# A change to a kernel

A Trainium2 kernel in raw Bass. Each change is traced through the code before it is run; then its result is given, and at the end why.

## The inputs

From the reference program:

~~~python
kernel_name = 'mk_adaln_ffn_d2_seqx_r4_058f0b'
~~~

The reference program's inputs, by name, type and shape:

~~~text
x: float32 [32, 64, 1024]
itok_B_0_7: int32 [32]
itok_B_78_3631: int32 [32]
L0_cond_W: float32 [1024, 1024]
L0_cond_Wr: float32 [8, 1024]
L0_cond_A: float32 [8, 16, 1024]
L0_cond_B: float32 [8, 1024, 16]
L0_ffn_Wq: float32 [64, 1024]
L0_ffn_Wr: float32 [48, 64]
L0_ffn_aux_keys: float32 [256, 64]
L0_ffn_aux_values: float32 [256, 1024]
L0_ffn_Wvd: float32 [64, 1024]
L0_ffn_Wvu: float32 [1024, 64]
L0_ffn_Wu1: float32 [256, 1024]
L0_ffn_bu1: float32 [256]
L0_ffn_Wu2: float32 [1, 256]
L0_ffn_bu2: float32 [1]
L0_ffn_gate_w1: float32 []
L0_ffn_gate_bias: float32 []
L0_ffn_log_rel: float32 [256]
L1_cond_log_dt: float32 [64]
L1_cond_C: float32 [64, 64, 2]
L1_cond_log_A_real: float32 [64, 64]
L1_cond_A_imag: float32 [64, 64]
L1_cond_D: float32 [64]
L1_ffn_c1_w: float32 [16, 1024]
L1_ffn_c2_w: float32 [3584, 16]
L1_ffn_w1: float32 [3584, 1024]
L1_ffn_w2t: float32 [3584, 1024]
~~~

## The kernel

This version passes the check below. Parts that the changes do not touch are left out, as marked.

~~~python
from contextlib import ExitStack
import numpy as np
import concourse.bass as bass
from concourse import mybir
F32 = mybir.dt.float32
F16 = mybir.dt.float16
I32 = mybir.dt.int32
ALU = mybir.AluOpType
ACT = mybir.ActivationFunctionType
AX_X = mybir.AxisListType.X
P = 128
B, H, L = 32, 64, 1024
TOK = B * H
KT = L // P
GT = 512
NG = TOK // GT
TPG = GT // P
BPT = P // H
HPG = H // NG
NE, RK = 8, 16
BOT, RD, NS = 64, 48, 256
UH = 256
SN = 64
TA, TB = 32, 32
RANK, INTER, BLK = 16, 3584, 64
IT = INTER // P
CI = 4
# ... lines 28 to 31 left out
STEP = 2
NT = TOK // P
SPC = NT // STEP
ST = STEP * P
# ... lines 36 to 39 left out
S_W = 64.0
S_R = 16.0
TWO_PI = 6.283185
LN2_HI, LN2_LO = 0.693359375, -2.12194440e-4
MAGIC = 12582912.0
# ... lines 45 to 69 left out
    def take(self, shape, dt=F32, parts=P):
        n = int(np.prod(shape))
        words = n if dt != F16 else (n + 1) // 2
        words = (words + 7) // 8 * 8
        ap = self.region[0:parts, self.at:self.at + words]
        if dt != F32:
            ap = ap.bitcast(dt)
        ap = ap[:, 0:n]
        self.at += words
        assert self.at <= self.words, (self.at, self.words)
        if len(shape) == 2:
            ap = ap.rearrange("p (a b) -> p a b", a=shape[0])
        elif len(shape) == 3:
            ap = ap.rearrange("p (a b c) -> p a b c", a=shape[0], b=shape[1])
        return ap
def build(nc, xT, WT, WrT, AT, BT, WqT, Wr, Wr2T, keysT, valuesT, WvdT, WvuT, Wu1T, packed, Dh, c1P, c2T, w1L, w2, ids,
          lens, out):
    with ExitStack() as ctx:
        def sem(name):
            return ctx.enter_context(nc.semaphore(name))
        OUT = ctx.enter_context(nc.sbuf_tensor("OUT", [P, KT, TOK], F32))
        XF = ctx.enter_context(nc.sbuf_tensor("XF", [P, KT * TOK], F32))
        WORDS = 20440
        AR = ctx.enter_context(nc.sbuf_tensor("AR", [P, WORDS], F32))
        PS = ctx.enter_context(nc.psum_tensor("PS", [P, 8, 512], F32))
# ... lines 95 to 100 left out
        assert xr.at == KT * TOK
        xr = Arena(XF, KT * TOK)
        fsp = [xr.take([KT, TOK], F16) for _ in range(2)]
        a = Arena(AR, WORDS)
        cst = a.take([K_N])
        lrel = cst[:, K_REL:K_REL + NS]
# ... lines 107 to 111 left out
        z_all = AR[:, z_at:z_at + TOK]
        zsp = stage[0].bitcast(F16).rearrange("p (g t) -> p g t", g=NG)
# ... lines 114 to 117 left out
        Qsp = [a.take([KT, BOT + 1], F16) for _ in range(2)]
        Rsp = [a.take([KT, NE], F16) for _ in range(2)]
        h32 = a.take([2, GT])
        sq = a.take([GT])
        acc = a.take([GT])
        ones = sq[:, 0:P]
        gl = a.take([2, GT])
        Gx, gTs = gl[:, 0, :], gl[:, 1, :]
        hg32 = a.take([GT])
        kf = hg32[0:TA, :].rearrange("p (h b) -> p h b", h=HPG)
        hgsp = [a.take([GT], F16) for _ in range(2)]
        ksp = [a.take([HPG, TB], F16, TA) for _ in range(2)]
        qT = a.take([GT])
        MK = a.take([2 * NS])
        AV = a.take([2, 2 * BOT])
        SA = a.take([2 * NS])
        tm = a.take([NS])
# ... lines 135 to 139 left out
        st = a.take([3, TOK // P])
        seall = a.take([TOK // P])
        nm = a.take([2])
        v8 = a.take([8])
        gate = a.take([12, NT])
# ... lines 145 to 151 stand in the diff
        wvu32 = c.take([L])
        wvu = [c.take([L], F16) for _ in range(2)]
        ident = cst[:, C_ID:C_ID + P]
        diag = [x.rearrange("p (t c) -> p t c", t=TPG) for x in (gl[:, 0, :], gl[:, 1, :], MK, SA)]
# ... lines 156 to 160 left out
        t_ = [small[:, 6 + i, :] for i in range(9)]
# ... lines 162 to 167 left out
        a1s = f.take([TOK], F16, C1R)
        c2s = f.take([INTER], F16, C1R)
        mk_at = f.at
        mtok = [f.take([2, CI * P], F16) for _ in range(2)]
        mk = f.take([2, CI * P], F16)
        fst = [f.take([512]) for _ in range(2)]
# ... lines 174 to 180 stand in the diff
        id32 = f2.take([P])
# ... lines 182 to 188 stand in the diff
        f2.at = m_at
        y32 = f2.take([2, KT * 2 * B])
        f2.at = mk_at
        ymask = f2.take([KT, 2 * B])
# ... lines 193 to 201 left out
        s_pre = sem("prep_product")
        s_prev = sem("prep_evacuated")
# ... lines 204 to 210 left out
        s_gTs = sem("gates_turned_in_sbuf")
# ... lines 212 to 226 left out
        s_e = sem("attention_exp_done")
        s_st = sem("token_sums_ready")
        s_str = sem("token_sums_read")
        s_rexp = sem("state_exp_small")
# ... lines 231 to 235 left out
        s_kc = sem("taps_split")
# ... lines 237 to 239 left out
        s_pool = sem("pool_step")
# ... lines 241 to 265 left out
        s_aux = sem("memory_out_ready")
        s_x1 = sem("x1_ready")
# ... lines 268 to 277 left out
        s_fhi = sem("ffn_weight_hi_made")
        s_flo = sem("ffn_weight_lo_made")
# ... lines 280 to 286 left out
        s_nk = sem("tile_counts_made")
# ... lines 288 to 293 left out
        START = 4
        from_start = [s_str, s_scr, s_hev, s_kc, s_gl, s_oadd, s_sq, s_x1, s_y, s_yh, s_yl, s_a1l, s_oa, s_o, s_e]
        pieces = [
            (Rsp[0], Rsp[1], WrT.rearrange("(k p) e -> p k e", p=P), [KT, NE], S_R),
            (Asp[0], Asp[1], AT.rearrange("(k p) e -> p k e", p=P), [KT, P], S_W),
        ]
        wt = WT.rearrange("(k p) o -> k p o", p=P)
        pieces += [(Wsp[0][:, k, :], Wsp[1][:, k, :], wt[k], [L], S_W) for k in range(KT)]
        pieces += [
            (Bsp[0], Bsp[1], BT, [L], S_W),
            (Qsp[0][:, :, 0:BOT], Qsp[1][:, :, 0:BOT], WqT.rearrange("(k p) e -> p k e", p=P), [KT, BOT], 1.0),
        ]
        u1v = Wu1T.rearrange("(k p) e -> p k e", p=P)
        pieces += [(U1[0][:, 4 * i:4 * i + 4, :], U1[1][:, 4 * i:4 * i + 4, :], u1v[:, 4 * i:4 * i + 4, :], [4, UH], 1.0)
                   for i in range(2)]
        NPC = len(pieces)
        N_A = 2
# ... lines 311 to 316 stand in the diff
            return BANK0[o] if is_first else 2 + o % 2
        def staged(n, shape):
            s = stage[n % 4][:, 0:int(np.prod(shape))]
            return s.rearrange("p (a b) -> p a b", a=shape[0]) if len(shape) == 2 else s
        def head_of(x, h, n):
            v = x.rearrange("p k (b h) -> p k h b", h=H)
            return v[:, :, bass.ds(h, n), :] if n > 1 else v[:, :, bass.ds(h, 1), :].rearrange("p k c b -> p k (c b)")
        def tok(g):
            return bass.ds(g * GT, GT)
        idv = ids.rearrange("(t c) -> c t", c=BPT)
        small_loads = [(cst, packed), (Dall[TA - 1:TA, :], Dh)]
        small_loads += [(ids_i[H * i:H * i + H, :], idv[i].partition_broadcast(H)) for i in range(BPT)]
        vT = OUT[:, :, (NG - 1) * GT:(NG - 1) * GT + NS]
        spare = OUT[:, :, NG * GT - NS:NG * GT]
# ... lines 331 to 336 stand in the diff
                         WvdT.rearrange("(k p) e -> p k e", p=P)[:, 4 * i:4 * i + 4, :]) for i in range(2)]
        NSF = len(small_loads)
        w1v = w1L.rearrange("t p c -> (t p) c")
        def w1_source(pair, q):
            return w1v[bass.ds(pair * P, P), q * 512:q * 512 + 512]
        def w2_source(it, half):
            return w2[bass.ds(it * P, P), half * 512:half * 512 + 512]
        def as4(x):
            return x.rearrange("p (k i) -> p k i", k=4)
        N_C1, N_W1, N_C2, N_W2 = 2, 2 + 2 * CI, 2 + 2 * CI + 8, 2 + 2 * CI + 8 + 6
# ... lines 347 to 369 left out
        def w1_flat(part):
            return w1r[part].rearrange("p a b c -> p (a b c)")
        def ring_slot(part, ring, at):
            flat = w1_flat(part) if ring == 1 else w2r[part].rearrange("p a b -> p (a b)")
            return flat[:, at:at + 512]
        POOL_DEN, POOL_HALF = 31, 34
        PREV = 5
        KST_FIRST, KST_GROUP = 32, 32 * HPG
        def tap_rows(i, g, hh):
            src = kp[i][bass.ds(g * HPG + hh, 1), 0:L]
            return bass.AP(tensor=src.tensor, offset=src.offset, ap=[[TB, TA], [1, TB]])
        block = ctx.enter_context(nc.Block())
        @block.sync
        def _(sp):
            xv = xT.rearrange("(k p) t -> p k t", p=P)
            ov = out.rearrange("(k p) t -> p k t", p=P)
            for n, (hi, lo, src, shape, _) in enumerate(pieces):
                if n == N_A:
                    for k in range(0, KT, 2):
                        sp.dma_start(OUT[:, k:k + 2, 0:GT], xv[:, k:k + 2, 0:GT]).then_inc(s_xp[k // 2], 16)
# ... lines 390 to 393 left out
                if n == N_A + 3:
                    for dst, fold_src in small_loads[NSM:]:
                        sp.dma_start(dst, fold_src, allow_slow_non_contiguous=True).then_inc(s_fold, 16)
# ... lines 397 to 399 left out
            sp.wait_ge(s_pre, 3)
            sp.wait_ge(s_prev, PREV)
            with sp.Fori(0, NG - 1) as g:
                sp.wait_ge(s_xh, XP + g)
                sp.dma_start(OUT[:, :, tok(g + 1)], xv[:, :, tok(g + 1)]).then_inc(s_x, 16)
                sp.wait_ge(s_kc, START + 2 * g + 2)
# ... lines 406 to 408 left out
            sp.wait_ge(s_u, 2 * NG)
            for i in range(2):
                sp.dma_start(wvu32[BOT * i:BOT * i + BOT, :], WvuT).then_inc(s_wvu, 16)
            sp.wait_ge(s_kc, START + 2 * NG)
            for i in range(2):
                for hh in range(HPG):
                    sp.dma_start(tap_rows(i, NG - 1, hh), ksp[i][:, hh, :]).then_inc(s_kst, 16)
            sp.wait_ge(s_aux, KT * NG)
            sp.dma_start(len_i, lens.partition_broadcast(P)).then_inc(s_lenl, 16)
            sp.dma_start(posF, packed[:, C_POS:C_POS + KT], allow_slow_non_contiguous=True).then_inc(s_lenl, 16)
            sp.dma_start(id32, packed[:, C_ID:C_ID + P], allow_slow_non_contiguous=True).then_inc(s_lenl, 16)
            sp.wait_ge(s_kst, 32 + 32 * HPG * NG)
# ... lines 421 to 425 left out
            def piece(n, par, dst, src, first=False):
                if not first:
                    sp.wait_ge(s_fhi, n - 1)
                    sp.wait_ge(s_flo, n - 1)
                sp.dma_start(dst, src).then_inc(s_fst[par], 16)
# ... lines 431 to 441 left out
            def w1_piece(q, par):
                src = w1L[0:1, 0:P, 0:512]
                at = (q // 2) * (P * KT * PAIR) + (2 * (q % 2) + par) * 512
                src = bass.AP(tensor=src.tensor, offset=src.offset + at, ap=[[KT * PAIR, P], [1, 512]])
                piece(N_C1 + 2 * q + par, par, fst[par], src)
            def c2_piece(q, par):
                piece(N_W1 + 2 * (q - 4) + par, par, fst[par][0:C1R, 0:CPC],
                      c2T[:, bass.ds((2 * (q - 4) + par) * CPC, CPC)])
            with sp.Fori(0, 4) as q:
                heads(q, w1_piece)
            with sp.Fori(4, 7) as q:
# ... lines 453 to 463 left out
            with sp.Fori(0, NC - BODY, BODY) as s:
# ... lines 465 to 468 left out
            for j in range(SPC):
                w = 4 if j < SPC - 1 else 2
                for o in range(0, KT, w):
                    sp.wait_ge(s_oa, START + OP * (SPC * (NC - 1) + j) + (o + w) // 2)
                    sp.dma_start(ov[:, o:o + w, j * ST:j * ST + ST], OUT[:, o:o + w, j * ST:j * ST + ST]).then_inc(s_out, 16)
                    stores += 1
            sp.wait_ge(s_out, 16 * stores)
        @block.tensor
        def _(pe):
            def mm3(dst, lhs, rhs, k, n, more=False):
                (lh, ll), (rh, rl) = lhs, rhs
# ... lines 480 to 485 stand in the diff
                for n in range(2):
                    for k in range(KT):
                        mm = pe.matmul(PS[:, 4, NS + BOT * n:NS + BOT * n + BOT], vT[:, k, n * P:n * P + P], vdT[k],
# ... lines 489 to 497 stand in the diff
                    if part:
                        pe.wait_ge(s_eTs, 2 * g + 1)
                    for t in range(2 * part, 2 * part + 2):
                        for n in range(2):
                            at = ((t % 2) * 2 + n) * P
                            mm = pe.transpose(PS[:, 6, at:at + P], e_g[:, t, n * P:n * P + P], ident)
                    mm.then_inc(s_eT, 1)
                    return
                pe.wait_ge(s_eTs, 2 * g + 2)
                for n in range(2):
                    mm = pe.matmul(PS[:, 7, :], AV[:, n, :], eT[:, n, :], start=(n == 0), stop=(n == 1))
                mm.then_inc(s_z, 1)
            def group(g, is_first=False):
                def x_split(k):
                    if is_first and k % 2 == 0:
                        pe.wait_ge(s_xh, k // 2 + 1)
                        pe.wait_ge(s_xl, k // 2 + 1)
                def base(o, ks=range(KT)):
                    for k in ks:
                        mm3(PS[:, h_bank(o, is_first), :], [w[:, k, o * P:o * P + P] for w in Wsp],
                            [x[:, k, :] for x in xsp], k, KT, more=True)
                def lora(o):
                    dst = PS[:, h_bank(o, is_first), :]
                    (bh, bl), (gh, gl_) = [w[:, o * P:o * P + P] for w in Bsp], hgsp
                    pe.matmul(dst, bh, gh, start=False, stop=False)
                    pe.matmul(dst, bh, gl_, start=False, stop=False)
                    pe.matmul(dst, bl, gh, start=False, stop=True).then_inc(s_base, 1)
# ... lines 525 to 539 left out
                    mm.then_inc(s_gT, 1)
                if is_first:
                    pe.wait_ge(s_shi, N_A)
                    pe.wait_ge(s_slo, N_A)
                    for k in range(KT):
# ... lines 545 to 550 stand in the diff
                        for o in range(WIDE):
# ... lines 552 to 565 stand in the diff
                        lora(o)
                else:
                    pe.wait_ge(s_xh, XP + g)
                    pe.wait_ge(s_xl, XP + g)
                    logits()
                    pe.wait_ge(s_scr, START + TPG * g)
                    down()
                    for o in range(KT):
# ... lines 574 to 583 left out
                        if o == 2:
                            pe.wait_ge(s_str, START + g)
                        if 2 <= o < 5:
                            read_memory(g - 1, o - 2)
                pe.wait_ge(s_one, 1)
                pe.wait_ge(s_kc, START + 2 * g)
                for k in range(KT):
                    pe.wait_ge(s_hh, KT * g + k + 1)
                    pe.wait_ge(s_hl, KT * g + k + 1)
                    mm = mm3(PS[0:BOT + 1, 5, :], [w[:, k, :] for w in Qsp], [x[:, k, :] for x in hsp], k, KT)
                mm.then_inc(s_q, 1)
                if not is_first:
                    pe.wait_ge(s_zc, g)
                for n in range(2):
                    for k in range(KT):
                        mm = mm3(PS[:, 6 + n, :], [w[:, k, n * P:n * P + P] for w in U1], [x[:, k, :] for x in hsp], k, KT)
                    mm.then_inc(s_u, 1)
                pe.wait_ge(s_qT, g + 1)
                def scores(t):
# ... lines 603 to 608 stand in the diff
                for h in range(HPG):
                    mm = pe.matmul(PS[0:TA, 5, h * TB:h * TB + TB], ph[1][:, h, :], ph[0][:, h, :], start=True, stop=True)
                mm.then_inc(s_k, 1)
                pe.wait_ge(s_sq, START + 2 * KT * g + 2 * KT)
                pe.wait_ge(s_gl, START + 2 * g + 2)
                for t in range(TPG):
                    c = slice(t * P, t * P + P)
                    pe.matmul(PS[:, 6, t:t + 1], qT[0:BOT + 1, c], cst[0:BOT + 1, C_E64:C_E64 + 1], start=True, stop=True)
# ... lines 617 to 619 left out
                mm.then_inc(s_st, 1)
                scores(2)
                scores(3)
            group(0, is_first=True)
# ... lines 624 to 648 stand in the diff
            with pe.Fori(0, H // 8) as q:
                for i in range(8):
                    pair = i // 2
                    if i % 2 == 0:
# ... lines 653 to 655 left out
                    for d in range(KT):
                        dst = bank[:, d:KT, i % 2, :]
                        th, tl = [t[:, (KT - 1 - d) * P:(KT - d) * P] for t in toep[i % 4]]
                        uh, ul = [head_of(u[:, 0:KT - d, :], q * 8 + i, 1) for u in fsp]
                        pe.matmul(dst, th, uh, start=(d == 0), stop=False)
                        pe.matmul(dst, th, ul, start=False, stop=False)
                        mm = pe.matmul(dst, tl, uh, start=False, stop=(d == KT - 1))
                    mm.then_inc(s_cv, 1)
            pe.wait_ge(s_fhi, N_C1)
            pe.wait_ge(s_flo, N_C1)
            pe.wait_ge(s_yh, START + H // 2)
            pe.wait_ge(s_yl, START + H // 2)
            def rank_product(g):
                pe.wait_ge(s_a1l, START + g - 1)
                for k in range(KT):
                    mm = mm3(PS[0:C1R, 6 + g % 2, :], [w[:, k, :] for w in c1s], [y[:, k, g * GT:g * GT + GT] for y in fsp], k, KT)
# ... lines 672 to 679 stand in the diff
                T = STEP * j + t
                pe.matmul(PS[:, t, :], a1s[:, T * P:T * P + P], c2s[:, bass.ds(s * CI * P, CI * P)],
                          start=True, stop=True).then_inc(s_in, 1)
            def hidden(n, phase, j, t):
                if not first(n):
                    pe.wait_ge(s_m, STEP * n + t - 1)
                T, (a_, b_) = STEP * j + t, W1_SLOTS[phase]
                dst = PS[:, 2 + t, :]
                def operands(k):
                    if isinstance(k, int):
                        y = [x[:, k, T * P:T * P + P] for x in fsp]
                        return y, [w[:, a_:b_ + 1:b_ - a_, k, :] for w in w1r]
                    y = [x[:, bass.ds(k, 1), T * P:T * P + P].rearrange("p a b -> p (a b)") for x in fsp]
                    return y, [w[:, a_:b_ + 1:b_ - a_, bass.ds(k, 1), :].rearrange("p s a b -> p s (a b)") for w in w1r]
                (yh, yl), (wh, wl) = operands(0)
                pe.matmul(dst, yh, wh, start=True, stop=False)
                pe.matmul(dst, yh, wl, start=False, stop=False)
                with pe.Fori(1, tiles[T]) as k:
                    (kh, kl), (vh, vl) = operands(k)
                    pe.matmul(dst, kh, vh, start=False, stop=False)
                    pe.matmul(dst, kh, vl, start=False, stop=False)
                    pe.matmul(dst, kl, vh, start=False, stop=False)
                pe.matmul(dst, yl, wh, start=False, stop=True).then_inc(s_g1, 1)
            def turn(n, t):
                pe.wait_ge(s_mh, STEP * n + t + 1)
                pe.wait_ge(s_ml, STEP * n + t + 1)
                if not first(n):
                    pe.wait_ge(s_mTs, STEP * n + t - 1)
                for part in range(2):
                    for i in range(CI):
# ... lines 710 to 719 stand in the diff
                inter(0, 0, 0, t)
            for t in range(STEP):
                rank_product(2 + t)
                turn(0, t)
            pe.wait_ge(s_a1h, NG)
            pe.wait_ge(s_a1l, START + NG)
            def chunk(s, phase, last=False):
                for j in range(SPC):
# ... lines 728 to 731 left out
                    if more:
                        for t in range(STEP):
                            inter(n + 1, s + wrap, nj, t)
                    pe.wait_ge(s_mTs, STEP * n + STEP)
                    for o in range(KT):
                        if j == 0 and o in (0, KT // 2):
                            pe.wait_ge(s_fhi, N_W2 + PPC * s + (2 if o else 0))
                            pe.wait_ge(s_flo, N_W2 + PPC * s + (2 if o else 0))
                        if o % 2 == 0:
                            pe.wait_ge(s_oa, START + OP * n + o // 2 - 1)
                        dst = PS[:, 6 + o // 2 % 2, (o % 2) * ST:(o % 2) * ST + ST]
                        for k in range(CI):
                            r = (CI * phase + k) % RING
                            mm = mm3(dst, [w[:, r, o * P:o * P + P] for w in w2r], [msp[j % 2][:, part, k, :] for part in range(2)],
# ... lines 746 to 748 left out
                        if more and o < STEP:
                            if wrap and o == 0:
                                pe.wait_ge(s_fhi, N_W2 + PPC * s + 14)
                                pe.wait_ge(s_flo, N_W2 + PPC * s + 14)
                            hidden(n + 1, nphase, nj, o)
                        if more and o in (4, 5):
                            turn(n + 1, o - 4)
            with pe.Fori(0, NC - BODY, BODY) as s:
# ... lines 757 to 760 left out
        def _(act):
            act.wait_ge(s_pz, 2)
            for dst, src in small_loads[:NSM]:
                act.dma_start(dst, src, allow_slow_non_contiguous=True).then_inc(s_small, 16)
            def hi_piece(n):
                hi, _, _, shape, scale = pieces[n]
                act.wait_ge(s_stage[n % 4], 16 * (n // 4 + 1))
                act.activation(hi, staged(n, shape), ACT.Copy, scale=scale).then_inc(s_shi, 1)
            def folded():
                act.wait_ge(s_pre, 2)
                act.activation(fold_rk, PS[0:RD, 4, 0:NS], ACT.Copy).then_inc(s_prev, 1)
                act.activation(MK[0:BOT, NS:2 * NS], fold_keys, ACT.Copy, scale=BOT ** -0.5).then_inc(s_prev, 1)
                for i in range(2):
                    act.activation(AV[:, :, BOT * i:BOT * i + BOT], PS[:, 4, NS:NS + 2 * BOT].rearrange("p (n c) -> p n c", n=2),
                                   ACT.Copy).then_inc(s_prev, 1)
            hi_piece(0)
            hi_piece(1)
            for n in range(N_A, NPC):
                if n == N_A:
                    for k in range(0, KT, 2):
# ... lines 781 to 793 stand in the diff
                               PS[:, 6, :].rearrange("p (t n c) -> p n t c", t=2, n=2), ACT.Copy).then_inc(s_eTs, 1)
            def reading(g):
                act.wait_ge(s_z, g + 1)
                act.activation(z_all[:, bass.ds(g * GT, GT)], PS[:, 7, :], ACT.Copy).then_inc(s_zc, 1)
            def group(g, is_first=False, last=False):
# ... lines 799 to 801 left out
                act.activation(gTs, PS[:, 4, :], ACT.Copy).then_inc(s_gTs, 1)
                act.wait_ge(s_hg, g + 1)
                act.activation(hgsp[0], hg32, ACT.Copy).then_inc(s_hgh, 1)
                for o in range(KT):
# ... lines 806 to 808 left out
                    act.activation(h32[:, o % 2, :], PS[:, h_bank(o, is_first), :], ACT.Copy, scale=1.0 / S_W).then_inc(s_hev, 1)
                    act.wait_ge(s_hev, START + KT * g + o + 1)
                    act.activation(hsp[0][:, o, :], h32[:, o % 2, :], ACT.Copy).then_inc(s_hh, 1)
                    if not is_first and o in (2, 3):
# ... lines 813 to 818 stand in the diff
                            act.activation(ph[i], ph[i], ACT.Sin, scale=TWO_PI).then_inc(s_phd, 1)
                        for i in range(2):
                            act.activation(mg[i], mg[i], ACT.Exp).then_inc(s_phd, 1)
                if not last:
                    act.wait_ge(s_x, 16 * g + 16)
                    act.activation(xsp[0], OUT[:, :, tok(g + 1)], ACT.Copy).then_inc(s_xh, 1)
                act.wait_ge(s_q, g + 1)
                act.activation(qT[0:BOT + 1, :], PS[0:BOT + 1, 5, :], ACT.Copy).then_inc(s_qT, 1)
# ... lines 827 to 829 left out
                for t in range(TPG):
                    act.wait_ge(s_t, TPG * g + t + 1)
                    at = bass.ds(TPG * g + t, 1)
                    act.activation(e_g[:, t, :], tm, ACT.Exp, bias=nm[:, t % 2:t % 2 + 1],
# ... lines 834 to 838 left out
            group(0, is_first=True)
            with act.Fori(1, NG - 1) as g:
                group(g)
            group(NG - 1, last=True)
            for half in range(2):
                turned_memory(NG - 1, half)
            reading(NG - 1)
            act.wait_ge(s_wvu, 32)
            act.activation(wvu[0], wvu32, ACT.Copy, scale=S_W).then_inc(s_wh, 1)
            act.wait_ge(s_un, 1)
            act.activation(gate[:, 7, :], gate[:, 6, :], ACT.Sigmoid, bias=scal[:, 2:3], scale=scal[:, 1:2]).then_inc(s_sg, 1)
            def high_memory(g):
                act.wait_ge(s_zg, g + 1)
                act.activation(zsp[:, bass.ds(g, 1), :].rearrange("p a t -> p (a t)"), z_all[:, bass.ds(g * GT, GT)],
                               ACT.Copy).then_inc(s_zh, 1)
            high_memory(0)
            for g in range(NG):
# ... lines 856 to 862 stand in the diff
            act.activation(len_f, len_i, ACT.Copy).then_inc(s_lenf, 1)
            def piece(n, par, dst, src, scale):
                act.wait_ge(s_fst[par], 8 * (n - par) + 16)
                act.activation(dst, src, ACT.Copy, scale=scale).then_inc(s_fhi, 1)
            for n in range(N_C1):
                piece(n, n, c1s[0][:, 4 * n:4 * n + 4, :], fst[n][:, 0:4 * C1R].rearrange("p (k c) -> p k c", k=4), S_W)
            def w1_piece(q, par):
                piece(N_C1 + 2 * q + par, par, w1_flat(0)[:, bass.ds((2 * q + par) * 512, 512)], fst[par], S_W)
            def c2_piece(q, par):
                piece(N_W1 + 2 * (q - 4) + par, par, c2s[:, bass.ds((2 * (q - 4) + par) * CPC, CPC)],
                      fst[par][0:C1R, 0:CPC], S_R)
            def convolved(q, pieces_of):
                for pair in range(4):
                    act.wait_ge(s_y, START + 4 * q + pair + 1)
                    act.activation(head_of(fsp[0], q * 8 + pair * 2, 2), y32[:, pair % 2, :].rearrange("p (k c b) -> p k c b", k=KT, c=2),
                                   ACT.Copy).then_inc(s_yh, 1)
                    if pair % 2:
                        pieces_of(q, pair // 2)
            with act.Fori(0, 4) as q:
                convolved(q, w1_piece)
            with act.Fori(4, 8) as q:
                convolved(q, c2_piece)
            def first_w2(j):
                tile, half = w2_first[j]
                piece(N_C2 + j, j % 2, ring_slot(0, 2, tile * L + half * 512), fst[j % 2], S_W)
            def high_rank(g):
                act.wait_ge(s_a1, g + 1)
                act.activation(a1s[:, g * GT:g * GT + GT], PS[0:C1R, 6 + g % 2, :], ACT.Copy, scale=1.0 / S_W).then_inc(s_a1h, 1)
            def high(n, t):
                act.wait_ge(s_m, STEP * n + t + 1)
                if not first(n):
                    act.wait_ge(s_mT, STEP * n + t - 1)
                act.activation(mtok[t][:, 0, :], m32, ACT.Copy, scale=1.0 / S_W).then_inc(s_mh, 1)
            def turned(n, t, buf):
                act.wait_ge(s_mT, STEP * n + t + 1)
                if not first(n):
                    act.wait_ge(s_o, START + OP * (n - 1))
                act.activation(msp[buf][:, :, :, t * P:t * P + P],
                               PSH[:, 4 + t, :].rearrange("p (a i c) -> p a i c", a=2, i=CI), ACT.Copy).then_inc(s_mTs, 1)
# ... lines 902 to 916 left out
            def chunk(s, phase, last=False):
                what = chunk_pieces(s, phase, last)
                def pieces_of(js):
                    for j in js:
# ... lines 921 to 924 left out
                        elif j == 2:
                            act.wait_ge(s_g1, NT * s + 1)
                        elif j == 10:
                            act.wait_ge(s_g1, NT * s + NT)
# ... lines 929 to 931 left out
                        piece(N_W2 + PPC * s + j, j % 2, ring_slot(0, ring, at), fst[j % 2], S_W)
# ... lines 933 to 945 left out
            with act.Fori(0, NC - BODY, BODY) as s:
# ... lines 947 to 950 left out
        def _(dve):
            done = [0]
            def step(ins):
                ins.then_inc(s_dve, 1)
                done[0] += 1
                dve.wait_ge(s_dve, done[0])
            dve.memset(zpad, 0.0).then_inc(s_pz, 1)
            dve.memset(Dall, 0.0).then_inc(s_pz, 1)
            def lo_piece(n):
                hi, lo, _, shape, scale = pieces[n]
                dve.wait_ge(s_shi, n + 1)
                dve.scalar_tensor_tensor(out=lo, in0=staged(n, shape), scalar=scale, in1=hi, op0=ALU.mult,
                                         op1=ALU.subtract).then_inc(s_slo, 1)
            for n in range(N_A + KT):
                if n == N_A:
                    for k in range(0, KT, 2):
                        dve.wait_ge(s_xh, k // 2 + 1)
                        dve.tensor_tensor(xsp[1][:, k:k + 2, :], OUT[:, k:k + 2, 0:GT], xsp[0][:, k:k + 2, :], ALU.subtract)\
                           .then_inc(s_xl, 1)
                lo_piece(n)
            dve.memset(Qsp[0][:, :, BOT:BOT + 1], 1.0).then_inc(s_dve, 1)
            dve.memset(Qsp[1][:, :, BOT:BOT + 1], 0.0).then_inc(s_one, 1)
# ... lines 973 to 978 stand in the diff
            dve.wait_ge(s_pool, POOL_DEN)
            dve.reciprocal(t_[0], t_[0]).then_inc(s_dsm, 1)
            for n in range(N_A + KT, NPC):
                lo_piece(n)
# ... lines 983 to 989 left out
            def split_taps(g):
                dve.wait_ge(s_k, g + 1)
                dve.wait_ge(s_kst, KST_FIRST + g * KST_GROUP)
                step(dve.tensor_scalar(kf, PS[0:TA, 5, :].rearrange("p (h b) -> p h b", h=HPG), 2.0 * S_W, None, ALU.mult))
                step(dve.scalar_tensor_tensor(out=kf[:, :, TB - 1], in0=Dall[:, bass.ds(g * HPG, HPG)], scalar=S_W,
                                              in1=kf[:, :, TB - 1], op0=ALU.mult, op1=ALU.add))
                dve.tensor_copy(ksp[0], kf).then_inc(s_kc, 1)
                dve.wait_ge(s_kc, START + 2 * g + 1)
                dve.tensor_tensor(ksp[1], kf, ksp[0], ALU.subtract).then_inc(s_kc, 1)
            def token_sums(g):
                dve.wait_ge(s_st, g + 1)
                dve.tensor_copy(st[:, :, bass.ds(TPG * g, TPG)], PS[:, 6, 0:3 * TPG].rearrange("p (a t) -> p a t", a=3))\
                   .then_inc(s_str, 1)
            def variances():
                dve.wait_ge(s_str, START + NG)
                dve.wait_ge(s_sq, START + 2 * KT * NG)
# ... lines 1006 to 1011 left out
            def group(g, last=False):
# ... lines 1013 to 1016 left out
                for i in range(2):
                    eq, cand, one = t8(1), t8(2), t8(3 + i)
                    top, first = gs[:, i, :], gs[:, 5, :]
                    step(dve.tensor_reduce(top, Lg, AX_X, ALU.max))
# ... lines 1021 to 1037 left out
                dve.wait_ge(s_gTs, g + 1)
# ... lines 1039 to 1044 left out
                for o in range(KT):
                    dve.wait_ge(s_hh, KT * g + o + 1)
                    dve.tensor_tensor(hsp[1][:, o, :], h32[:, o % 2, :], hsp[0][:, o, :], ALU.subtract).then_inc(s_hl, 1)
                    dve.tensor_tensor(OUT[:, o, tok(g)], OUT[:, o, tok(g)], h32[:, o % 2, :], ALU.add).then_inc(s_oadd, 1)
                if not last:
                    dve.wait_ge(s_xh, XP + g + 1)
                    dve.tensor_tensor(xsp[1], OUT[:, :, tok(g + 1)], xsp[0], ALU.subtract).then_inc(s_xl, 1)
                for t in range(TPG):
                    dve.wait_ge(s_sc, TPG * g + t + 1)
                    dve.tensor_tensor(SA.rearrange("p (a n) -> p a n", a=2), PS[:, 1 + 3 * (t % 2), :].rearrange("p (a n) -> p a n", a=2),
                                      lrel.unsqueeze(1).broadcast_to([P, 2, NS]), ALU.add).then_inc(s_scr, 1)
                    dve.wait_ge(s_scr, START + TPG * g + t + 1)
                    step(dve.max(v8, SA[:, 0:NS]))
                    dve.wait_ge(s_e, START + TPG * g + t)
                    step(dve.match_replace(tm, v8, SA[:, 0:NS], -3.0e38))
                    step(dve.tensor_tensor(tm, tm, SA[:, 0:NS], ALU.is_equal))
                    step(dve.scalar_tensor_tensor(out=tm, in0=tm, scalar=-BIG, in1=SA[:, NS:2 * NS], op0=ALU.mult, op1=ALU.add))
                    dve.tensor_reduce(nm[:, t % 2:t % 2 + 1], tm, AX_X, ALU.max, negate=True).then_inc(s_t, 1)
# ... lines 1063 to 1066 left out
                    if t == 2 and last:
                        dve.wait_ge(s_lv, 2)
                        dve.tensor_reduce(gate[:, 3, 0:1], gate[:, 2, :], AX_X, ALU.add).then_inc(s_lvs, 1)
                if not last:
                    split_taps(g)
            for g in range(NG):
                group(g, last=(g == NG - 1))
            dve.wait_ge(s_gsum, 1)
            step(dve.tensor_scalar(gate[:, 3, 1:2], PS[:, 3, 0:1], 1.0 / TOK, 1e-6, ALU.mult, ALU.add))
# ... lines 1076 to 1083 left out
            step(dve.tensor_tensor(gate[:, 8, :], gate[:, 8, :], gate[:, 7, :], ALU.mult))
            dve.wait_ge(s_e, START + NG * TPG)
            step(dve.reciprocal(gate[:, 9, :], seall))
            step(dve.tensor_tensor(gate[:, 10, :], gate[:, 8, :], gate[:, 9, :], ALU.mult))
            for g in range(NG):
# ... lines 1089 to 1095 stand in the diff
            def gated_memory(g):
                dve.wait_ge(s_gb, g + 1)
# ... lines 1098 to 1114 stand in the diff
                        k = o - 1
                        dve.wait_ge(s_uh, KT * g + k + 1)
                        dve.tensor_tensor(fsp[1][:, k, tok(g)], OUT[:, k, tok(g)], fsp[0][:, k, tok(g)], ALU.subtract)\
                           .then_inc(s_ul, 1)
            dve.wait_ge(s_lenf, 1)
            dve.wait_ge(s_aux, KT * NG)
            for k in range(KT):
# ... lines 1122 to 1132 stand in the diff
                dve.scalar_tensor_tensor(out=lo, in0=src, scalar=scale, in1=hi, op0=ALU.mult, op1=ALU.subtract).then_inc(s_flo, 1)
            for n in range(N_C1):
                c = [x[:, 4 * n:4 * n + 4, :] for x in c1s]
                piece(n, c[1], fst[n][:, 0:4 * C1R].rearrange("p (k c) -> p k c", k=4), c[0], S_W)
            def w1_piece(q, par):
                c = [w1_flat(part)[:, bass.ds((2 * q + par) * 512, 512)] for part in range(2)]
                piece(N_C1 + 2 * q + par, c[1], fst[par], c[0], S_W)
            def c2_piece(q, par):
                c = c2s[RB:RB + RANK, bass.ds((2 * (q - 4) + par) * CPC, CPC)]
                piece(N_W1 + 2 * (q - 4) + par, c, fst[par][RB:RB + RANK, 0:CPC], c, S_R)
# ... lines 1143 to 1164 left out
            with dve.Fori(0, 4) as q:
                convolved(q, w1_piece)
            with dve.Fori(4, 8) as q:
                convolved(q, c2_piece)
            def first_w2(j):
                tile, half = w2_first[j]
                hi, lo = [ring_slot(part, 2, tile * L + half * 512) for part in range(2)]
                piece(N_C2 + j, lo, fst[j % 2], hi, S_W)
            def low_rank(g):
                dve.wait_ge(s_a1h, g + 1)
                c = a1s[2 * RB:2 * RB + RANK, g * GT:g * GT + GT]
                dve.scalar_tensor_tensor(out=c, in0=PS[2 * RB:2 * RB + RANK, 6 + g % 2, :], scalar=1.0 / S_W, in1=c,
                                         op0=ALU.mult, op1=ALU.subtract).then_inc(s_a1l, 1)
            def mask(n, t):
                sc = PS[:, t, :].rearrange("p (k i) -> p k i", i=BLK)
                dve.wait_ge(s_in, STEP * n + t + 1)
                if not first(n) or t:
                    dve.wait_ge(s_mk, STEP * n + t)
                dve.tensor_reduce(bm, sc, AX_X, ALU.max).then_inc(s_bm, 1)
                dve.wait_ge(s_bm, STEP * n + t + 1)
                if not first(n):
                    dve.wait_ge(s_m, STEP * n + t - 1)
                dve.tensor_tensor(mk[:, t, :].rearrange("p (k i) -> p k i", i=BLK), sc,
                                  bm.unsqueeze(2).broadcast_to([P, CI * P // BLK, BLK]), ALU.is_equal).then_inc(s_mk, 1)
            def masked(n, t):
                dve.wait_ge(s_mk, STEP * n + t + 1)
                dve.wait_ge(s_g1, STEP * n + t + 1)
                if not first(n) or t:
                    dve.wait_ge(s_ml, STEP * n + t)
                dve.scalar_tensor_tensor(out=m32, in0=PS[:, 2 + t, :], scalar=0.0, in1=mk[:, t, :], op0=ALU.max,
                                         op1=ALU.mult).then_inc(s_m, 1)
            def low(n, t):
                dve.wait_ge(s_mh, STEP * n + t + 1)
# ... lines 1198 to 1215 left out
            def chunk(s, phase, last=False):
# ... lines 1217 to 1223 left out
                for j in range(SPC):
# ... lines 1225 to 1227 left out
                    def add(a):
                        dve.wait_ge(s_o, START + OP * n + a + 1)
                        c = OUT[:, 2 * a:2 * a + 2, j * ST:j * ST + ST]
                        dve.scalar_tensor_tensor(out=c, in0=PS[:, 6 + a % 2, :].rearrange("p (o t) -> p o t", o=2),
                                                 scalar=1.0 / S_W, in1=c, op0=ALU.mult, op1=ALU.add).then_inc(s_oa, 1)
# ... lines 1233 to 1254 left out
        def _(pool):
            done = [0]
            def step(ins):
                ins.then_inc(s_pool, 1)
                done[0] += 1
                pool.wait_ge(s_pool, done[0])
# ... lines 1261 to 1301 left out
            pool.wait_ge(s_rexp, 2)
# ... lines 1303 to 1421 left out
~~~

## The check

Each version is built for the chip and then run in the instruction-level simulator with its race detector on. The run must end, and the outputs must be finite and agree with the reference within bounds. A version can fail by a data race, a semaphore race, a deadlock, NaN or inf, wrong values, a read of memory that it has not written, or a refusal by the build. The simulator fills memory that was never written with NaN and refuses most reads of bytes that still belong to an earlier tile.

## Change 1, to the kernel above

~~~diff
--- before.py
+++ after.py
@@ -145,7 +145,12 @@
         b5 = gate[:, 0:NE, :].rearrange("p a b -> p (a b)").rearrange("p (t e) -> p t e", t=NT)
         zpad = gate[:, NE:12, :].rearrange("p a b -> p (a b)").bitcast(F16)
         ids_i = tm[:, 0:TOK // P].bitcast(I32)
-        ids_f = tm[:, TOK // P:2 * TOK // P]
+        ids_f = tm[:, NT:2 * NT]
+        len0_i = tm[:, 2 * NT:2 * NT + B].bitcast(I32)
+        len0_f = tm[:, 4 * NT:4 * NT + B]
+        nkf = tm[:, 6 * NT:8 * NT].rearrange("p (a t) -> p a t", a=2)
+        nk_i = tm[:, 8 * NT:9 * NT].bitcast(I32)
+        assert B == 2 * NT
         Dall = a.take([H], F32, TA)
         c = Arena(AR, WORDS)
         c.at = u1_at
@@ -174,7 +179,6 @@
         m32 = f.take([CI * P])
         bm = f.take([BLK // 8])
         idF = f.take([P], F16)
-        nk_i = f.take([NT], I32)
         f2 = Arena(AR, WORDS)
         f2.at = w2_at
         toep = [[f2.take([L], F16) for _ in range(2)] for _ in range(4)]
@@ -182,7 +186,6 @@
         len_i = f2.take([B], I32)
         len_f = f2.take([B])
         posF = f2.take([KT])
-        nkf = f2.take([2, NT])
         f2.at = w2_at + (RING + RING - 2) * L // 2
         c1s = [f2.take([KT, C1R], F16) for _ in range(2)]
         assert f2.at <= m_at
@@ -311,6 +314,7 @@
         XP = KT // 2
         BANK0 = [2, 3, 5, 6, 7, 2, 3, 2]
         WIDE = 5
+        X1_BANK = [4, 6, 7]
         DVE_LO = (0, 3, 6)
         assert KT - 1 not in DVE_LO
         def h_bank(o, is_first):
@@ -331,6 +335,7 @@
         fold_keys, fold_rk = spare[0:BOT, 0, :], spare[0:RD, 1, :]
         fold_wr, fold_wr2 = spare[0:RD, 2, 0:BOT], spare[0:BOT, 3, 0:RD]
         vdT = [spare[:, 4 + k // 4, BOT * (k % 4):BOT * (k % 4) + BOT] for k in range(KT)]
+        small_loads += [(len0_i, lens.partition_broadcast(P))]
         NSM = len(small_loads)
         small_loads += [(fold_wr, Wr), (fold_wr2, Wr2T), (fold_keys, keysT), (vT, valuesT.rearrange("(k p) n -> p k n", p=P))]
         small_loads += [(spare[:, 4 + i, :].rearrange("p (k e) -> p k e", k=4),
@@ -480,6 +485,7 @@
                 pe.matmul(dst, lh, rh, start=(k == 0), stop=False)
                 pe.matmul(dst, lh, rl, start=False, stop=False)
                 return pe.matmul(dst, ll, rh, start=False, stop=(k == n - 1 and not more))
+            tiles = []
             def fold():
                 pe.wait_ge(s_fold, 16 * (NSF - NSM))
                 pe.matmul(PS[0:RD, 4, 0:NS], fold_wr2, fold_keys, start=True, stop=True).then_inc(s_pre, 1)
@@ -489,9 +495,8 @@
                                        start=(k == 0), stop=(k == KT - 1))
                 mm.then_inc(s_pre, 1)
             def fold_router():
-                pe.wait_ge(s_prev, 4)
+                pe.wait_ge(s_gTs, 1)
                 pe.matmul(PS[0:BOT, 4, 0:NS], fold_wr, fold_rk, start=True, stop=True).then_inc(s_pre, 1)
-                pe.wait_ge(s_prev, PREV)
             def read_memory(g, part):
                 if part < 2:
                     pe.wait_ge(s_e, START + TPG * g + 2 * part + 2)
@@ -545,6 +550,8 @@
                         x_split(k)
                         down([k])
                     logits()
+                    pe.wait_ge(s_nk, 1)
+                    tiles.extend(pe.value_load(nk_i[0:1, t:t + 1], min_val=2, max_val=KT) for t in range(NT))
                     for k in range(KT):
                         pe.wait_ge(s_shi, N_A + k + 1)
                         pe.wait_ge(s_slo, N_A + k + 1)
@@ -552,14 +559,15 @@
                             base(o, [k])
                         if k == 5:
                             fold()
-                    fold_router()
                     pe.wait_ge(s_shi, NPC)
                     pe.wait_ge(s_slo, NPC)
+                    pe.wait_ge(s_prev, 4)
                     turn_gates()
                     pe.wait_ge(s_hgh, g + 1)
                     pe.wait_ge(s_hgl, g + 1)
                     for o in range(WIDE):
                         lora(o)
+                    fold_router()
                     for o in range(WIDE, KT):
                         pe.wait_ge(s_hev, START + max(i for i in range(o) if BANK0[i] == BANK0[o]) + 1)
                         base(o)
@@ -603,6 +611,8 @@
                     pe.wait_ge(s_scr, START + TPG * g + t - 1)
                     pe.matmul(PS[:, 1 + 3 * (t % 2), :], qT[0:BOT, t * P:t * P + P], MK[0:BOT, :],
                               start=True, stop=True).then_inc(s_sc, 1)
+                if is_first:
+                    pe.wait_ge(s_prev, PREV)
                 scores(0)
                 scores(1)
                 pe.wait_ge(s_L, g + 1)
@@ -624,25 +634,24 @@
             with pe.Fori(1, NG - 1) as g:
                 group(g)
             group(NG - 1)
+            read_memory(NG - 1, 0)
             pe.wait_ge(s_lvs, 1)
             pe.matmul(PS[:, 3, 0:1], ones, gate[:, 3, 0:1], start=True, stop=True).then_inc(s_gsum, 1)
-            for part in range(3):
-                read_memory(NG - 1, part)
-            pe.wait_ge(s_kc, START + 2 * NG)
+            read_memory(NG - 1, 1)
+            read_memory(NG - 1, 2)
             for g in range(NG):
                 pe.wait_ge(s_dg, g + 1)
                 pe.matmul(PS[:, g, :], ones, diag[g].rearrange("p t c -> p (t c)"), start=True, stop=True).then_inc(s_gb, 1)
             pe.wait_ge(s_wh, 1)
             pe.wait_ge(s_wl, 1)
-            with pe.Fori(0, NG) as g:
+            for g in range(NG):
                 pe.wait_ge(s_zh, g + 1)
                 pe.wait_ge(s_zl, g + 1)
                 for o in range(KT):
-                    pe.wait_ge(s_x1, START + KT * g + o - 3)
-                    z = zsp[:, bass.ds(g, 1), :].rearrange("p a t -> p (a t)")
-                    pe.matmul(PS[:, 4 + o % 4, :], wvu[0][:, o * P:o * P + P], z, start=True, stop=False)
-                    pe.matmul(PS[:, 4 + o % 4, :], wvu[1][0:BOT, o * P:o * P + P], z[0:BOT, :], start=False, stop=True)\
-                      .then_inc(s_aux, 1)
+                    pe.wait_ge(s_x1, START + KT * g + o - 2)
+                    dst = PS[:, X1_BANK[(KT * g + o) % 3], :]
+                    pe.matmul(dst, wvu[0][:, o * P:o * P + P], zsp[:, g, :], start=True, stop=False)
+                    pe.matmul(dst, wvu[1][0:BOT, o * P:o * P + P], zsp[0:BOT, g, :], start=False, stop=True).then_inc(s_aux, 1)
             pe.wait_ge(s_uh, KT * NG)
             pe.wait_ge(s_ul, len(DVE_LO) * NG)
             pe.wait_ge(s_ulp, (KT - len(DVE_LO)) * NG)
@@ -672,8 +681,6 @@
                 mm.then_inc(s_a1, 1)
             rank_product(0)
             rank_product(1)
-            pe.wait_ge(s_nk, 1)
-            tiles = [pe.value_load(nk_i[0:1, t:t + 1], min_val=2, max_val=KT) for t in range(NT)]
             def inter(n, s, j, t):
                 if not first(n):
                     pe.wait_ge(s_mk, STEP * n + t - 1)
@@ -710,10 +717,12 @@
                         at = (part * CI + i) * P
                         mm = pe.transpose(PSH[:, 4 + t, at:at + P], mtok[t][:, part, i * P:i * P + P], idF)
                 mm.then_inc(s_mT, 1)
+            pe.wait_ge(s_fhi, N_W1)
+            pe.wait_ge(s_flo, N_W1)
+            for t in range(STEP):
+                hidden(0, 0, 0, t)
             pe.wait_ge(s_fhi, N_C2)
             pe.wait_ge(s_flo, N_C2)
-            for t in range(STEP):
-                hidden(0, 0, 0, t)
             pe.wait_ge(s_a1h, 1)
             pe.wait_ge(s_a1l, START + 1)
             for t in range(STEP):
@@ -781,13 +790,12 @@
                         act.wait_ge(s_xp[k // 2], 16)
                         act.activation(xsp[0][:, k:k + 2, :], OUT[:, k:k + 2, 0:GT], ACT.Copy).then_inc(s_xh, 1)
                 hi_piece(n)
-                if n == N_A + KT:
+                if n == N_A + 3:
+                    act.wait_ge(s_pool, POOL_HALF)
+                    act.activation(t_[1], t_[1], ACT.Sin, scale=TWO_PI).then_inc(s_rexp, 1)
+                    act.activation(t_[2], t_[2], ACT.Sin, scale=TWO_PI / 2).then_inc(s_rexp, 1)
+                if n == N_A + KT - 1:
                     folded()
-            act.wait_ge(s_pre, 3)
-            act.activation(MK[0:BOT, 0:NS], PS[0:BOT, 4, 0:NS], ACT.Copy, scale=RD ** -0.5).then_inc(s_prev, 1)
-            act.wait_ge(s_pool, POOL_HALF)
-            act.activation(t_[1], t_[1], ACT.Sin, scale=TWO_PI).then_inc(s_rexp, 1)
-            act.activation(t_[2], t_[2], ACT.Sin, scale=TWO_PI / 2).then_inc(s_rexp, 1)
             def turned_memory(g, half):
                 act.wait_ge(s_eT, 2 * g + half + 1)
                 act.activation(eT[:, :, half * 2 * P:half * 2 * P + 2 * P].rearrange("p n (t c) -> p n t c", t=2),
@@ -813,6 +821,9 @@
                         turned_memory(g - 1, o - 2)
                     if not is_first and o == 5:
                         reading(g - 1)
+                    if is_first and o == 4:
+                        act.wait_ge(s_pre, 3)
+                        act.activation(MK[0:BOT, 0:NS], PS[0:BOT, 4, 0:NS], ACT.Copy, scale=RD ** -0.5).then_inc(s_prev, 1)
                     if o == (KT - 1 if is_first else 4):
                         act.wait_ge(s_ph, g + 1)
                         for i in range(3):
@@ -856,7 +867,7 @@
                 for o in range(KT):
                     act.wait_ge(s_x1, START + KT * g + o + 1)
                     act.activation(fsp[0][:, o, tok(g)], OUT[:, o, tok(g)], ACT.Copy).then_inc(s_uh, 1)
-                    if o == 2 and g + 1 < NG:
+                    if g + 1 < NG and o == 1:
                         high_memory(g + 1)
             act.wait_ge(s_lenl, 48)
             act.activation(idF, id32, ACT.Copy).then_inc(s_idf, 1)
@@ -973,6 +984,12 @@
             done[0] = 1
             dve.wait_ge(s_small, 16 * NSM)
             step(dve.tensor_copy(ids_f, ids_i))
+            step(dve.tensor_copy(len0_f, len0_i))
+            step(dve.tensor_reduce(nkf[:, 0, :], len0_f.rearrange("p (t c) -> p t c", c=BPT), AX_X, ALU.max))
+            step(dve.tensor_scalar(nkf[:, 1, :], nkf[:, 0, :], 1.0 / P, (P - 1.0) / P - 0.5 + 0.5 / P, ALU.mult, ALU.add))
+            step(dve.tensor_scalar(nkf[:, 1, :], nkf[:, 1, :], 2.0, float(KT), ALU.max, ALU.min))
+            step(dve.tensor_scalar(nkf[:, 0, :], nkf[:, 1, :], MAGIC, -MAGIC, ALU.add, ALU.add))
+            dve.tensor_copy(nk_i, nkf[:, 0, :]).then_inc(s_nk, 1)
             step(dve.tensor_tensor(b5, cst[:, C_EXP:C_EXP + NE].unsqueeze(1).broadcast_to([P, TOK // P, NE]),
                                    ids_f.unsqueeze(2).broadcast_to([P, TOK // P, NE]), ALU.is_equal))
             step(dve.tensor_scalar(b5, b5, 5.0, None, ALU.mult))
@@ -1089,7 +1106,6 @@
                 dve.tensor_tensor(diag[g], ident.unsqueeze(1).broadcast_to([P, TPG, P]),
                                   gate[:, 10, TPG * g:TPG * g + TPG].unsqueeze(2).broadcast_to([P, TPG, P]), ALU.mult)\
                    .then_inc(s_dg, 1)
-            split_taps(NG - 1)
             dve.wait_ge(s_wh, 1)
             dve.scalar_tensor_tensor(out=wvu[1][0:BOT, :], in0=wvu32[0:BOT, :], scalar=S_W, in1=wvu[0][0:BOT, :], op0=ALU.mult,
                                      op1=ALU.subtract).then_inc(s_wl, 1)
@@ -1098,17 +1114,24 @@
                 dve.wait_ge(s_zc, g + 1)
                 z = z_all[:, g * GT:g * GT + GT]
                 dve.tensor_tensor(z, z, PS[:, g, :], ALU.mult).then_inc(s_zg, 1)
+            def low_memory(g):
+                z = z_all[:, g * GT:g * GT + GT]
                 dve.wait_ge(s_zh, g + 1)
                 dve.wait_ge(s_zg, g + 1)
                 dve.tensor_tensor(zsp[BOT:2 * BOT, g, :], z[BOT:2 * BOT, :], zsp[BOT:2 * BOT, g, :], ALU.subtract).then_inc(s_zl, 1)
             gated_memory(0)
+            low_memory(0)
             for g in range(NG):
                 for o in range(KT):
                     dve.wait_ge(s_aux, KT * g + o + 1)
-                    dve.scalar_tensor_tensor(out=OUT[:, o, tok(g)], in0=PS[:, 4 + o % 4, :], scalar=1.0 / S_W, in1=OUT[:, o, tok(g)],
+                    dve.scalar_tensor_tensor(out=OUT[:, o, tok(g)], in0=PS[:, X1_BANK[(KT * g + o) % 3], :], scalar=1.0 / S_W, in1=OUT[:, o, tok(g)],
                                              op0=ALU.mult, op1=ALU.add).then_inc(s_x1, 1)
-                    if o == 2 and g + 1 < NG:
+                    if g + 1 < NG and o == 1:
                         gated_memory(g + 1)
+                    if g + 1 < NG and o == 4:
+                        low_memory(g + 1)
+                    if g == 0 and o == 5:
+                        split_taps(NG - 1)
                     if o in DVE_LO:
                         continue
                     if o - 1 in DVE_LO:
@@ -1122,11 +1145,6 @@
                 for c in range(2):
                     ins = dve.tensor_scalar(ymask[:, k, c * B:c * B + B], len_f, posF[:, k:k + 1], 1.0 / S_W, ALU.is_gt, ALU.mult)
             ins.then_inc(s_ym, 1)
-            step(dve.tensor_reduce(nkf[:, 0, :], len_f.rearrange("p (t c) -> p t c", c=BPT), AX_X, ALU.max))
-            step(dve.tensor_scalar(nkf[:, 1, :], nkf[:, 0, :], 1.0 / P, (P - 1.0) / P - 0.5 + 0.5 / P, ALU.mult, ALU.add))
-            step(dve.tensor_scalar(nkf[:, 1, :], nkf[:, 1, :], 2.0, float(KT), ALU.max, ALU.min))
-            step(dve.tensor_scalar(nkf[:, 0, :], nkf[:, 1, :], MAGIC, -MAGIC, ALU.add, ALU.add))
-            dve.tensor_copy(nk_i, nkf[:, 0, :]).then_inc(s_nk, 1)
             dve.wait_ge(s_ym, 1)
             def piece(n, lo, src, hi, scale):
                 dve.wait_ge(s_fhi, n + 1)
~~~

### Trace

1. Hunks in order.
- `tm` gains `len0_i` (words 32:64), `len0_f` (64:96), `nkf` (96:128) and `nk_i` (128:144). The old `nk_i` and `nkf` go.
- `X1_BANK = [4, 6, 7]`. `small_loads` gains `len0_i`.
- PE: `fold_router` waits on `s_gTs` and moves after `lora(0..4)`. `turn_gates` waits `s_prev` 4. `scores` waits `PREV` in the first group. The `value_load`s move into group 0.
- PE tail: `read_memory(NG-1, 0)` goes ahead of `s_lvs`. The `s_kc` wait goes. The memory-output loop is unrolled over three banks. `hidden(0,...)` waits only for `N_W1`.
- ACT: the two Sin move to piece 5, `folded()` to piece 9, the MK copy to `o == 4`. `high_memory` moves to `o == 1`.
- DVE: tile counts move early, `split_taps(NG-1)` goes into the output loop, `low_memory` is split off.

2. `tm` space. `tm = a.take([NS])` has 256 words, and with NT = 16 the last word used is 143. B = 32 equals 2·NT. The slices are disjoint. `len0_i` is int32 loaded from `lens.partition_broadcast(P)`, as `len_i` is. `NSM` is now 5, and the DVE waits `16 * NSM` before reading. The fold group's `NSF - NSM` is unchanged, since both grow by one.

3. Tile counts. Each DVE operation is a `step`, and the last copy raises `s_nk` to 1. PE waits that, then loads 16 registers. Could `tm` be overwritten first? The next printed write is `match_replace(tm, ...)`, behind `s_sc`, which PE raises in `scores(0)`, after the loads in its program. The lifetime closes. The reduce over `(t c)` with c = 2 yields 16 counts, as before. Sixteen live registers across more loops is new, but the final loops already held them.

4. Does the early `s_nk` wait starve its own producer? The DVE reaches it after `lo_piece` 0..9, which need `s_shi` 10. ACT issues `hi_piece(9)` before `folded()` at n = 9. `folded()` waits `s_pre` 2, from PE `fold()` at k = 5, which needs `s_shi` 8 and `s_nk`. No cycle there.

5. ACT now waits `s_pool >= POOL_HALF` (34) after piece 5. Could Pool step 34 need the DVE reciprocal, `s_dsm`, raised only after `lo_piece(9)`? That would be a cycle, since pieces 6..9 sit behind ACT's wait. Pool's lines up to 1301 are left out. The printed lines show `POOL_DEN` 31 feeding the reciprocal of `t_[0]`, while the Sin arguments are `t_[1]` and `t_[2]`, which are different buffers. No printed line links them, so no cycle is shown.

6. Bank 4 in group 0. `fold()` writes it; `folded()` raises `s_prev` 1..4; PE waits 4 before `turn_gates()`. ACT copies bank 4 to `gTs` and raises `s_gTs`. `fold_router` waits `s_gTs` 1 and writes bank 4, raising `s_pre` 3. ACT at `o == 4` waits 3, copies to `MK`, and raises `s_prev` to 5. PE has issued `lora(4)` and `fold_router` without needing ACT beyond `s_gTs`, so ACT's wait is met. `base(5..7)` uses banks 2, 3, 2. `scores(1)` writes bank 4 only after `s_prev` 5, which also covers the `MK` read. The `fold_rk` bytes in `spare` stay safe: SP loads later tokens only after `s_pre` 3 and `s_prev` 5. ACT needs `s_x` only after its o loop, so no cycle.

7. Tail, bank 6. `token_sums(NG-1)` reads `PS[:, 6, 0:12]` on the DVE, and `read_memory(NG-1, 0)` transposes into bank 6. Formerly `s_lvs` stood between, and it follows `variances()`, which waits `s_str` START+4. Now the only wait is `s_e >= START + 12 + 2`. What does that imply? `s_e` for t = 1 follows `s_t` for t = 1, hence every DVE instruction before that `tensor_reduce`. If `token_sums` is called after t = 0, it is ordered; after t = 1 or 2 it is not, and PE's write could race with the read. `scores(3)` waits only for the t = 1 add, which does not settle it. The call stands in lines 1063 to 1066, left out, necessarily before the `t == 2 and last` block. The Trainium skill's PSUM page makes two engines on one bank and quadrant at once an error, so this matters; the printed lines leave it open.

8. Remaining tail. `gsum` uses bank 3. Part 1 waits `s_eTs` 13 from ACT, which does not depend on `s_gsum` for its turned copy. `gb` uses banks 0..3.

9. Output loop. Product i uses bank `X1_BANK[i % 3]` and waits `s_x1 >= START + i - 2`. For i = 3 that is one read done, product 0, which had bank 4. For i = 8 it is product 5, bank index 2, the same. For i = 31 it is product 28, index 1, the same. DVE reads the same index. First use of bank 7: ACT's `reading(NG-1)` read it before `high_memory(0)`, whose `s_zh` PE waits. Bank 6: `turned_memory` precedes on ACT likewise. Bank 4: its last `SA` add precedes `gated_memory(0)` on DVE, and PE waits `s_zl`.

10. Handshake for g+1. DVE after o = 1 runs `gated_memory(g+1)`, raising `s_zg`. ACT at o = 1 needs `s_x1` of o = 1, already raised, then runs `high_memory(g+1)`. DVE after o = 4 waits `s_zh` g+2. ACT does not need o = 2 before it. PE for the current group needs only `s_x1`. No cycle. For g = 0, `low_memory(0)` waits `s_zh` 1, which ACT raises after `s_zg` 1.

11. `split_taps(NG-1)` at g = 0, o = 5 reads bank 5, which `X1_BANK` avoids. `s_kst` 32+96·HPG/3·… is resolved directly: it is `KST_FIRST + 3 * KST_GROUP`, from the DMAs SP issues for groups 0..2 before its tail. The SP tail waits `s_kc` before the last tap stores. The later reuse of bank 5 by PE follows `s_ul` 12, whose DVE increments end after `split_taps`. The dropped `s_kc` wait is thereby replaced.

12. `hidden(0)`. `N_W1` = 10: two C1 pieces and eight W1 pieces, filling 4096 flat elements of `w1r`. `s_fhi` and `s_flo` of 10 cover them. `fsp` is covered by `s_yh` and `s_yl`. Banks 2 and 3 differ from `rank_product`'s 6 and 7, and the convolution's evacuations precede `s_yh`.

13. Weighing. Every printed dependency closes. Two points rest on left-out lines: the bank 6 read of step 7, which would be a race and is the riskier, and the `POOL_HALF` wait of step 5, which would be a deadlock. The line that would close step 7 is a `token_sums` call at t = 0, which makes the `s_e` wait sufficient. Neither is a shown fault, so the forecast is a pass with real doubt, a bank 6 race being the likeliest failure.

Verdict before the run: it passes the check (chance of passing: 62 in 100).

### Result

The version failed with a data race.

~~~text
PsumBankConflict: PSUM bank conflict (core 0): PE WRITE(PS) and the earlier DVE READ(PS) both use PSUM bank 6, partitions 0-31, and nothing orders them: the earlier instruction is DVE instruction #287 and engine PE is only synchronized with DVE instructions through #286.
Prior Instruction I-13001 : DVE TensorCopy wait:S[token_sums_ready]>=4 out=[dt.float32@AR_set+20020:[[20440, 128], [16, 3], [1, 4]]] in=[dt.float32@PS_set+3072:[[4096, 128], [1, 12]]]  update:S[token_sums_read]++1
Current Instruction I-2905 :  PE Matmult wait:S[attention_exp_done]>=18 out=[dt.float32@PS_set+3072:[[4096, 128], [1, 128]]] in=[dt.float32@AR_set+85:[[20440, 128], [1, 128]], dt.float32@AR_set+800:[[20440, 128], [1, 128]]] start_tensor_calc=True stop_tensor_calc=True is_transpose=True tile_size=(128, 128) tile_position=(0, 0) 
~~~

## Trying a fix

Step 7 found it: `token_sums(NG - 1)` is the message's prior DVE #287, reading bank 6. PE's transpose waits only for `s_e` 18, which covers DVE through #286. The repair can supply the loop's own wait, `s_str`, here at START + NG.

~~~diff
--- before.py
+++ after.py
@@ -635,4 +635,5 @@
                 group(g)
             group(NG - 1)
+            pe.wait_ge(s_str, START + NG)
             read_memory(NG - 1, 0)
             pe.wait_ge(s_lvs, 1)
~~~

The copy itself raises `s_str`, and START + NG = 8 is the fourth group's count, so the transpose follows that read. PE raises `s_st` before `scores(2)`, so the new wait needs nothing that PE has yet to issue. No space or count changes. The remaining risk is a later fault in the three-bank output loop, the moved `split_taps` or the early `hidden(0)`, which the first fault hid; the printed waits there close. Chance of passing: 85 in 100.

The patched version passed the check.

The passing run confirms that the wait on `s_str` removes the reported conflict and that no second fault shows; the patched version was not run on a chip. The patch cures the fault: the copy itself raises `s_str`. It gives up only the overlap of the first transposes with the `token_sums` copy and keeps the call ahead of `s_lvs`.

## Why change 1 failed

The deciding rule comes from the message and the Trainium skill's PSUM page: two engines on one bank and quadrant need a semaphore between them. Before the change, `pe.wait_ge(s_lvs, 1)` stood ahead of these transposes; its producer, the DVE reduce at `t == 2` of the last group, comes after the copy in the DVE's program order. The `token_sums` call stands in left-out lines, but the message places it: the copy, #287, directly follows #286, the reduce at t = 1, which is the last DVE instruction that the `s_e` wait covers. A chip could collide, or overwrite the sums before they are read (not run).

The trace in hindsight. Step 7 found the exact pair and conditions, and said that a `token_sums` call after t = 1 or 2 is not ordered. Step 13 still forecast a pass. The weighing was the error: "Neither is a shown fault" let an ordering that no printed line shows count toward a pass.

Step 7 did not compare the moved call with its printed loop form, where `pe.wait_ge(s_str, START + g)` precedes `read_memory(g - 1, 0)`. In the loop `pe.wait_ge(s_scr, START + TPG * g)` also stands ahead of the call and already follows the copy, so the presence of the `s_str` wait does not show whether `s_e` orders it. The tail losing its only counterpart, the `s_lvs` wait, pointed to the race, though as an inference and not a proof.

Step 5's possible deadlock at `POOL_HALF` did not happen: the patched version keeps that wait after piece 5 and ran to its end. Step 11's garbled sum is 32 + 3·32·16 = 1568. The recounts in steps 9 and 12 hold.

Step 8's `s_eTs` 13 is false: `pe.wait_ge(s_eTs, 2 * g + 1)` at g = 3 waits for 7, and `s_eTs` is not in `from_start`. Step 6's "without needing ACT beyond `s_gTs`" is also false, since PE waits for `s_hgh` ahead of the `lora` calls, and ACT raises it after `s_gTs`. ACT raises it ahead of its o loop, so the conclusion of no cycle stands.

To carry over. When a call is moved above a wait, compare it with its other call sites: if those carry a semaphore wait for the same PSUM bank, the moved call needs an equivalent one or a shown ordering after every earlier access of another engine to that bank and quadrant.
